# A change to a kernel

A Trainium2 kernel in raw Bass. Each change is traced through the code before it is run; then its result is given, and at the end why.

## The inputs

The reference program's inputs, by name, type and shape:

~~~text
x: float32 [2, 1024, 256]
cond_1024: float32 [2, 256]
L0_cond_router_w: float32 [8, 256]
L0_cond_router_t_w: float32 [8, 256]
L0_cond_router_bias: float32 [8]
L0_cond_sw1: float32 [512, 256]
L0_cond_sw3: float32 [512, 256]
L0_cond_sw2: float32 [256, 512]
L0_cond_rw1: float32 [8, 128, 256]
L0_cond_rw2: float32 [8, 256, 128]
L0_attn_inproj_f: float32 [256, 1024]
L0_attn_conv_w_f: float32 [512, 4]
L0_attn_conv_b_f: float32 [512]
L0_attn_xproj_f: float32 [512, 48]
L0_attn_dt_w_f: float32 [16, 512]
L0_attn_dt_b_f: float32 [512]
L0_attn_Alog_f: float32 [512, 16]
L0_attn_Dp_f: float32 [512]
L0_attn_outproj_f: float32 [512, 256]
L0_attn_inproj_b: float32 [256, 1024]
L0_attn_conv_w_b: float32 [512, 4]
L0_attn_conv_b_b: float32 [512]
L0_attn_xproj_b: float32 [512, 48]
L0_attn_dt_w_b: float32 [16, 512]
L0_attn_dt_b_b: float32 [512]
L0_attn_Alog_b: float32 [512, 16]
L0_attn_Dp_b: float32 [512]
L0_attn_outproj_b: float32 [512, 256]
L0_attn_gate_w: float32 [512, 256]
L0_attn_gate_b: float32 [256]
L0_attn_proj_w: float32 [256, 256]
L0_attn_proj_b: float32 [256]
L0_ffn_phi: float32 [256, 64, 32]
L0_ffn_W: float32 [64, 256, 256]
L0_ffn_b: float32 [64, 256]
~~~

## The kernel

This version passes the check below. Parts that the changes do not touch are left out, as marked.

~~~python
# ... lines 1 to 3 stand in the diff
from concourse import mybir
F32 = mybir.dt.float32
F32R = mybir.dt.float32r
ALU = mybir.AluOpType
ACT = mybir.ActivationFunctionType
AX_X = mybir.AxisListType.X
P = 128
BATCH, SEQ, DM = 2, 1024, 256
TOKENS = BATCH * SEQ
CT = 512
KC = DM // P
SHARED, EXPERTS, EXPERT_H, TOP_K = 512, 8, 128, 2
SU = SHARED // P
UNITS = SU + EXPERTS
def split_products(nc, out, lhs, rhs, first, last):
    for i, (x, y) in enumerate(((0, 0), (0, 1), (1, 0))):
        mm = nc.tensor.matmul(out, lhs[x], rhs[y], start=first and i == 0, stop=last and i == 2)
    return mm
def wait(eng, semaphore, value):
    if isinstance(value, int) and value <= 0:
        return
    eng.wait_ge(semaphore, value)
def moe_phase(nc, a, cond, ahead):
    with ExitStack() as ctx:
# ... lines 28 to 31 left out
        def sem(name):
            return ctx.enter_context(nc.semaphore("moe_" + name))
        NT = TOKENS // P
        CB, NC = SEQ // CT, TOKENS // CT
# ... lines 36 to 93 left out
        def _(sp):
# ... lines 95 to 104 left out
            ahead.load_vectors(sp, a)
            ahead.load_weights(sp, a, 0)
            for c in range(NC):
                b, h = divmod(c, CB)
                if c == 2:
                    for cc in range(KC):
                        sp.wait_ge(stored[0][cc], 16)
                    ahead.load_tokens(sp, cond, 0)
                for cc in range(KC):
                    sp.wait_ge(second_read, KC * c + cc + 1)
                    sp.dma_start(cond[2 * b, :, cc, h * CT:(h + 1) * CT], out_sb[:, cc, :]
                                 ).then_inc(stored[0][cc], 16)
                    sp.wait_ge(turned_back, KC * c + cc + 1)
                    sp.dma_start(cond[2 * b + 1, :, cc, (CB - 1 - h) * CT:(CB - h) * CT], rev_sb[:, cc, :]
# ... lines 119 to 122 left out
        def _(pe):
# ... lines 124 to 138 left out
            def chunk(c, first_chunk=False):
                xs = [[x_s[i][:, k, bass.ds(c * CT, CT)] for i in range(2)] for k in range(KC)]
                def hidden(u):
# ... lines 142 to 158 left out
                    else:
                        for t in range(CT // P):
                            for i in range(2):
                                gates = comb_s[i][:, t, u - SU:u - SU + 1].to_broadcast([P, P])
                                mm = nc.tensor.matmul(factor[:, t * P:(t + 1) * P], gates, ident_s[:],
# ... lines 164 to 188 left out
        def _(act):
            def high(s):
# ... lines 191 to 196 left out
                nc.scalar.activation(part(s, 0), SPLITS[s][0], ACT.Copy).then_inc(high_done, 1)
# ... lines 198 to 200 left out
            nc.scalar.activation(ident_s[:], ident[:], ACT.Copy).then_inc(ident_done, 1)
            act.wait_ge(summed, 1)
            nc.scalar.activation(prob[:], score[:], ACT.Sigmoid).then_inc(probs_done, 1)
            def high_hidden(c, u):
# ... lines 205 to 209 left out
                nc.scalar.activation(hid_s[0][:, u % HB, :], hid[:, u % 2, :], ACT.Copy).then_inc(hid_high, 1)
            def chunk(c, first_chunk=False):
# ... lines 212 to 221 left out
                for cc in range(KC):
# ... lines 223 to 225 left out
                    nc.scalar.activation(out_sb[:, cc, :], second[:, cc, :], ACT.Copy,
# ... lines 227 to 237 left out
        def _(dve):
# ... lines 239 to 244 left out
            nc.vector.tensor_copy(temb_wide[:], temb[:].unsqueeze(3).to_broadcast([P, KC, BATCH, P])
# ... lines 246 to 250 left out
            for b in range(BATCH):
                step = nc.vector.tensor_tensor(score[:, b * TPB:(b + 1) * TPB, :], logits[:, b * TPB:(b + 1) * TPB, :],
                                               t_logit[:, b, :].unsqueeze(1).to_broadcast([P, TPB, EXPERTS]), ALU.add)
# ... lines 254 to 256 left out
            link(nc.vector.tensor_tensor(score[:], prob[:], bias[:].unsqueeze(1).to_broadcast([P, NT, EXPERTS]), ALU.add))
            other = score[:].unsqueeze(2).to_broadcast([P, NT, EXPERTS, EXPERTS])
            own = score[:].unsqueeze(3).to_broadcast([P, NT, EXPERTS, EXPERTS])
            link(nc.vector.tensor_tensor(gt[:], other, own, ALU.is_gt))
            link(nc.vector.tensor_tensor(eq[:], other, own, ALU.is_equal))
            link(nc.vector.tensor_tensor(eq[:], eq[:], tri[:].unsqueeze(1).to_broadcast([P, NT, EXPERTS, EXPERTS]), ALU.mult))
# ... lines 263 to 265 left out
            link(nc.vector.tensor_tensor(comb[:], prob[:], mask[:], ALU.mult))
            link(nc.vector.tensor_reduce(den[:], comb[:], AX_X, ALU.add))
            link(nc.vector.tensor_scalar(big[:], den[:], 1e-9, None, ALU.is_gt))
            link(nc.vector.tensor_scalar(half[:], big[:], -1.0 / TOP_K, 1.0 / TOP_K, ALU.mult, ALU.add))
            link(nc.vector.tensor_scalar(den[:], den[:], 1e-9, None, ALU.add))
            link(nc.vector.reciprocal(rden[:], den[:]))
            link(nc.vector.tensor_tensor(rden[:], rden[:], big[:], ALU.mult))
            link(nc.vector.tensor_tensor(comb[:], comb[:], rden[:].unsqueeze(2).to_broadcast([P, NT, EXPERTS]), ALU.mult))
            link(nc.vector.tensor_tensor(mask[:], mask[:], half[:].unsqueeze(2).to_broadcast([P, NT, EXPERTS]), ALU.mult))
            link(nc.vector.tensor_tensor(comb[:], comb[:], mask[:], ALU.add))
            def chunk(c):
# ... lines 277 to 286 left out
                for u in range(UNITS):
                    dve.wait_ge(first_done, 2 * (UNITS * c + u) + 2)
                    dve.wait_ge(act_done, UNITS * c + u + 1)
                    wait(dve, hid_split, UNITS * c + u - 1)
                    nc.vector.tensor_tensor(hid[:, u % 2, :], act_h[:, u % 2, :], first[:, u % 3, 1, :],
                                            ALU.mult).then_inc(hid_done, 1)
                    if u >= 1:
                        low_hidden(u - 1)
                low_hidden(UNITS - 1)
                for cc in range(KC):
                    dve.wait_ge(second_read, KC * c + cc + 1)
                    wait(dve, stored[1][cc], 16 * c)
                    nc.vector.tensor_copy(rev_sb[:, cc, :], out_sb[:, cc, ::-1]).then_inc(turned_back, 1)
            chunk(0)
            with dve.Fori(1, NC) as c:
                chunk(c)
DIN, NST, DTR, TAPS = 512, 16, 16, 4
DC = DIN // P
GROUPS = 2 * BATCH
HALVES = SEQ // CT
PASSES = 2
Q = DC // PASSES
RG = 4
# ... lines 310 to 316 stand in the diff
IN_AT = (4, 7, 8, 11)
OUT_AT = (13, 15)
X_AT, DT_AT = 19, (21, 23)
CONV_AT = (9, 11, 13, 15)
TANH_AT = (13, 16, 17, 19)
SCALE_AT = (18, 20)
SOFT_AT = (3, 5)
ROWS_AT, NEXT_SOFT_AT = 22, (25, 27)
ADD_TAP_AT = (11, 12, 14, 16)
STEP_AT, NEXT_STEP_AT = 11, 30
TAP_AT = (18, 23, 27, 30)
SILU_AT = (27, 31, 35, 37)
# ... lines 329 to 334 stand in the diff
    def step(k, p):
        return [use for q in range(Q) for use in ((0, ("dt", k, p, q)), (1, ("z", k, p, q)))]
    order = feed(0)
    for k in range(BLOCKS):
        order += step(k, 1)
        if k + 1 < BLOCKS:
            order += [(dc % 2, ("u", k + 1, dc)) for dc in range(DC)]
        if k > 0:
            order += [(cc, ("out", k - 1, cc)) for cc in range(KC)]
        if k + 1 < BLOCKS:
            order += [(0, ("x", k + 1))] + step(k + 1, 0)
    order += [(cc, ("out", BLOCKS - 1, cc)) for cc in range(KC)]
    uses, count = {}, [0, 0]
    for bank, use in order:
        count[bank] += 1
        uses[use] = count[bank]
    return uses
class GateLoads:
    def __init__(self, nc, ctx):
        self.weights = ctx.enter_context(nc.sbuf_tensor("gate_weights", [P, 2 * KC, DM], F32))
        self.bias = ctx.enter_context(nc.sbuf_tensor("gate_bias", [P, KC], F32))
        self.loaded = ctx.enter_context(nc.semaphore("gate_loaded"))
    def load(self, sp, a):
        for dst, name in ((self.weights, "gatew"), (self.bias, "gateb")):
            sp.dma_start(dst[:], a[name]).then_inc(self.loaded, 16)
class FirstLoads:
    def __init__(self, nc, ctx):
        def sb(name, shape):
            return ctx.enter_context(nc.sbuf_tensor("scan_" + name, shape, F32))
        self.inw = sb("inw", [P, KC, 2 * DIN])
        self.xw = sb("xw", [P, DC, DTR + 2 * NST])
        self.dtw = sb("dtw", [DTR, DIN])
        self.vec = sb("vec", [P, 2, DC, NST + TAPS + 3])
        self.xin = sb("xin", [P, KC, CT])
        self.vecs, self.weights, self.xin_in = (ctx.enter_context(nc.semaphore("scan_" + n)) for n in ("vecs", "weights", "xin_in"))
        self.inw_in = [ctx.enter_context(nc.semaphore(f"scan_inw_in{k}")) for k in range(2)]
    def load_weights(self, sp, a, g):
        for k in range(2):
            sp.dma_start(self.inw[:, :, k * DIN:(k + 1) * DIN], a["inw"][g % 2][:, :, k * DIN:(k + 1) * DIN]
                         ).then_inc(self.inw_in[k], 16)
        for dst, name in ((self.xw, "xw"), (self.dtw, "dtw")):
            sp.dma_start(dst[:], a[name][g % 2]).then_inc(self.weights, 16)
    def load_vectors(self, sp, a):
        sp.dma_start(self.vec[:], a["vecs"]).then_inc(self.vecs, 16)
# ... lines 379 to 385 stand in the diff
        def ps(name, shape):
            return ctx.enter_context(nc.psum_tensor("scan_" + name, shape, F32))
        def sem(name):
            return ctx.enter_context(nc.semaphore("scan_" + name))
        inw, xw, dtw, vec, xin = ahead.inw, ahead.xw, ahead.dtw, ahead.vec, ahead.xin
        outw = sb("outw", [P, DC, DM])
        ident = sb("ident", [P, P])
        diag = sb("diag", [P, 2, DC, P])
        neg_a, cw, cb, dtb, dp = (vec[:, :, :, lo:hi] for lo, hi in (
            (0, NST), (NST, NST + TAPS), *((NST + TAPS + j, NST + TAPS + j + 1) for j in range(3))))
        u = sb("u", [P, DC, TAPS - 1 + SEQ])
        uc = sb("uc", [P, UCR, DC, CT])
        first_tap = sb("first_tap", [P, CT])
        th = sb("th", [P, 2, CT])
        thz = sb("thz", [P, Q, CT])
        dbl = sb("dbl", [DTR + 2 * NST, CT])
        delta, du, sz = (sb(n, [P, PASSES, Q, CT]) for n in ("delta", "du", "sz"))
        relu = sb("relu", [P, Q, CT])
        bc = sb("bc", [P, RG, 2, NR, CT])
        dbu = sb("dbu", [P, DBR, Q, CT])
        hc = sb("hc", [P, HCR, CT])
        carry = sb("carry", [P, DC, NST])
        yo = sb("yo", [P, KC, CT])
        ysum = ps("ysum", [P, Q, CT])
        hs = ps("hs", [P, HSR, CT])
        pb = ps("pb", [P, 2, CT])
        vecs, weights, xin_in, inw_in = ahead.vecs, ahead.weights, ahead.xin_in, ahead.inw_in
        outw_in, ident_in = sem("outw_in"), sem("ident_in")
        neg_done, zeroed, diag_done = sem("neg_done"), sem("zeroed"), sem("diag_done")
        bank_ready = [sem(f"bank_ready{i}") for i in range(2)]
        bank_free = [sem(f"bank_free{i}") for i in range(2)]
        u_done, tap_done, tap_added = sem("u_done"), sem("tap_done"), sem("tap_added")
        conv, uc_done, th_done, thz_done = sem("conv"), sem("uc_done"), sem("th_done"), sem("thz_done")
        bc_out = sem("bc_out")
        bc_in = [sem(f"bc_in{r}") for r in range(RG)]
# ... lines 421 to 426 stand in the diff
        USES = bank_uses()
        block = ctx.enter_context(nc.Block())
        def add_tap(engine, eng, k, dc):
            eng.wait_ge(tap_done, DC * k + dc + 1)
            engine.tensor_tensor(uc[:, k % UCR, dc, :], uc[:, k % UCR, dc, :], first_tap[:], ALU.add
                                 ).then_inc(tap_added, 1)
        def steps(engine, eng, k, p):
            w = PASSES * k + p
            for q in range(Q):
                eng.wait_ge(soft, 3 * Q * w + 2 * Q + q + 1)
                engine.tensor_tensor(delta[:, p, q, :], delta[:, p, q, :], relu[:, q, :], ALU.add
                                        ).then_inc(delta_done, 1)
            eng.wait_ge(uc_done, DC * (k + 1))
            for q in range(Q):
                eng.wait_ge(delta_done, Q * w + q + 1)
                engine.tensor_tensor(du[:, p, q, :], delta[:, p, q, :], uc[:, k % UCR, Q * p + q, :], ALU.mult
                                        ).then_inc(du_done, 1)
        @block.sync
        def _(sp):
            def load_outw(g):
                sp.dma_start(outw[:], a["outw"][g % 2]).then_inc(outw_in, 16)
            def rows(k):
                sp.wait_ge(bank_free[0], USES["x", k])
                sp.dma_start(bc_rows[k], dbl[DTR:DTR + 2 * NST, :]).then_inc(bc_out, 16)
# ... lines 451 to 457 stand in the diff
            def store(k):
                g, h = divmod(k, HALVES)
                for cc in range(KC):
                    sp.wait_ge(bank_free[cc], USES["out", k, cc])
                sp.dma_start(y_all[g][:, :, h * CT:(h + 1) * CT], yo[:]).then_inc(yo_stored, 16)
# ... lines 463 to 469 stand in the diff
                    for q in range(Q):
                        sp.wait_ge(bank_ready[0], USES["dt", k, 1, q])
                        sp.wait_ge(bank_ready[1], USES["z", k, 1, q])
                    if h == HALVES - 1:
                        ahead.load_weights(sp, a, g + 1)
                    ahead.load_tokens(sp, cond, k + 1)
                if k > 0:
                    store(k - 1)
                    if h == 0:
                        load_outw(g)
                if k + 1 < BLOCKS:
                    rows(k + 1)
            store(BLOCKS - 1)
            sp.wait_ge(yo_stored, 16 * BLOCKS)
        @block.tensor
        def _(pe):
            def claim(bank, *key):
                wait(pe, bank_free[bank], USES[key] - 1)
            def in_proj(k, dc):
                claim(dc % 2, "u", k, dc)
                if dc == 0:
                    pe.wait_ge(inw_in[0], 16 * (k // HALVES + 1))
# ... lines 492 to 496 left out
            def x_proj(k):
                pe.wait_ge(weights, 32 * (k // HALVES + 1))
                claim(0, "x", k)
                for dc in range(DC):
                    pe.wait_ge(uc_done, DC * k + dc + 1)
                    mm = nc.tensor.matmul(pb[0:DTR + 2 * NST, 0, :], xw[:, dc, :], uc[:, k % UCR, dc, :],
# ... lines 503 to 509 left out
            def z_gate(k, p, q):
                dc = Q * p + q
                claim(1, "z", k, p, q)
                if p == 0 and q == 0:
                    pe.wait_ge(inw_in[1], 16 * (k // HALVES + 1))
                for c in range(KC):
                    mm = nc.tensor.matmul(pb[:, 1, :], inw[:, c, DIN + dc * P:DIN + (dc + 1) * P], xin[:, c, :],
                                          start=(c == 0), stop=(c == KC - 1))
                mm.then_inc(bank_ready[1], 1)
            def dt_z(k, p, q):
                step_size(k, p, q)
                z_gate(k, p, q)
            def out_proj(k, cc, tiles=range(DC)):
                pe.wait_ge(yg_done, DC * k + tiles[-1] + 1)
                if k % HALVES == 0:
                    pe.wait_ge(outw_in, 16 * (k // HALVES + 1))
                claim(cc, "out", k, cc)
                for dc in tiles:
                    mm = nc.tensor.matmul(pb[:, cc, :], outw[:, dc, cc * P:(cc + 1) * P], uc[:, k % UCR, dc, :],
                                          start=(dc == 0), stop=(dc == DC - 1))
                if tiles[-1] == DC - 1:
                    mm.then_inc(bank_ready[cc], 1)
# ... lines 532 to 538 stand in the diff
                        nc.tensor.matmul(ysum[:, q, :], diag[:, k // HALVES % 2, Q * p + q, :], uc[:, k % UCR, Q * p + q, :],
                                         start=False, stop=False)
                    nc.tensor.matmul(ysum[:, q, :], ident[:], hc[:, s % HCR, :],
                                     start=(n == 0), stop=(n == NST - 1)).then_inc(ysum_done, 1)
            for dc in range(DC):
                in_proj(0, dc)
            x_proj(0)
            for q in range(Q):
                step_size(0, 0, q)
            for q in range(Q):
                z_gate(0, 0, q)
            pe.wait_ge(ident_in, 16)
            pe.wait_ge(diag_done, 2 * DC)
            for k in range(BLOCKS):
                for i in range(PASSES * NST):
                    if i in (0, 1):
                        dt_z(k, 1, i)
                    add_states(k, *divmod(i, NST))
                    if k + 1 < BLOCKS and i in IN_AT:
                        in_proj(k + 1, IN_AT.index(i))
                    if k > 0 and i in OUT_AT:
                        out_proj(k - 1, OUT_AT.index(i))
                    if k + 1 < BLOCKS and i == X_AT:
                        x_proj(k + 1)
                    if k + 1 < BLOCKS and i in DT_AT:
                        dt_z(k + 1, 0, DT_AT.index(i))
                    if k + 1 == BLOCKS and i in DT_AT:
                        out_proj(k, DT_AT.index(i), range(Q))
            for cc in range(KC):
                out_proj(BLOCKS - 1, cc, range(Q, DC))
        @block.scalar
        def _(act):
            def conv_in(k, dc):
                v = k // HALVES % 2
                bank = dc % 2
                act.wait_ge(bank_ready[bank], USES["u", k, dc])
                lo = TAPS - 1 + (k % HALVES) * CT
                nc.scalar.activation(u[:, dc, lo:lo + CT], pb[:, bank, :], ACT.Copy).then_inc(u_done, 1)
# ... lines 577 to 581 left out
                nc.scalar.activation(first_tap[:], u[:, dc, lo - TAPS + 1:lo - TAPS + 1 + CT], ACT.Copy,
# ... lines 583 to 587 left out
            def copy_rows(k):
                act.wait_ge(bank_ready[0], USES["x", k])
                wait(act, bc_out, 16 * k)
                nc.scalar.activation(dbl[:], pb[0:DTR + 2 * NST, 0, :], ACT.Copy).then_inc(bank_free[0], 1)
            def soft_in(k, p, q):
                dc = Q * p + q
                w = PASSES * k + p
                act.wait_ge(bank_ready[0], USES["dt", k, p, q])
                bias = dtb[:, k // HALVES % 2, dc]
                wait(act, delta_done, Q * (w - 1) + q + 1)
                wait(act, du_done, Q * (w - PASSES) + q + 1)
                nc.scalar.activation(delta[:, p, q, :], pb[:, 0, :], ACT.Abs, bias=bias).then_inc(soft, 1)
                nc.scalar.activation(relu[:, q, :], pb[:, 0, :], ACT.Relu, bias=bias).then_inc(bank_free[0], 1)
            def gate_tanh(k, p, q):
                act.wait_ge(bank_ready[1], USES["z", k, p, q])
                wait(act, bank_free[1], USES["z", k, p, q] - 1)
                nc.scalar.activation(thz[:, q, :], pb[:, 1, :], ACT.Tanh, scale=0.5).then_inc(thz_done, 1)
            def soft_exp(k, p, q):
                w = PASSES * k + p
                act.wait_ge(soft, 3 * Q * w + 2 * q + 1)
                nc.scalar.activation(delta[:, p, q, :], delta[:, p, q, :], ACT.Exp, scale=-1.0).then_inc(soft, 1)
            def soft_step(k, p, q):
                soft_in(k, p, q)
                gate_tanh(k, p, q)
                soft_exp(k, p, q)
            def soft_ln(k, p):
                w = PASSES * k + p
                for q in range(Q):
                    act.wait_ge(soft, 3 * Q * w + 2 * q + 2)
                    nc.scalar.activation(delta[:, p, q, :], delta[:, p, q, :], ACT.Ln, bias=1.0).then_inc(soft, 1)
            def keep(m):
# ... lines 619 to 629 stand in the diff
                if n == 0:
# ... lines 631 to 637 stand in the diff
                wait(act, yo_stored, 16 * k)
                act.wait_ge(bank_ready[cc], USES["out", k, cc])
                nc.scalar.activation(yo[:, cc, :], pb[:, cc, :], ACT.Copy, scale=0.5).then_inc(bank_free[cc], 1)
            act.wait_ge(vecs, 16)
            act.wait_ge(zeroed, 3)
            nc.scalar.activation(neg_a[:], neg_a[:], ACT.Exp).then_inc(neg_done, 1)
            for dc in range(DC):
                conv_in(0, dc)
                if dc >= 1:
                    conv_tanh(0, dc - 1)
            conv_tanh(0, DC - 1)
            copy_rows(0)
            for q in range(Q):
                soft_in(0, 0, q)
                soft_exp(0, 0, q)
            soft_ln(0, 0)
            act.wait_ge(neg_done, 2)
            for k in range(BLOCKS):
                for i in range(PASSES * NST):
                    decay(k, *divmod(i, NST))
                    if k == 0 and i < Q:
# ... lines 659 to 663 left out
                    if k + 1 < BLOCKS:
# ... lines 665 to 667 left out
                            conv_tanh(k + 1, TANH_AT.index(i))
                    if k > 0 and i in SCALE_AT:
                        scale_out(k - 1, SCALE_AT.index(i))
                    if k + 1 < BLOCKS:
                        if i == ROWS_AT:
                            copy_rows(k + 1)
                        if i in NEXT_SOFT_AT:
                            soft_step(k + 1, 0, NEXT_SOFT_AT.index(i))
                        if i == NEXT_SOFT_AT[-1] + 1:
                            soft_ln(k + 1, 0)
            for cc in range(KC):
                scale_out(BLOCKS - 1, cc)
        @block.gpsimd
        def _(pool):
            def inputs(k, p, n):
                m = PASSES * NST * k + p * NST + n
                if n == 0:
                    pool.wait_ge(du_done, Q * (PASSES * k + p + 1))
                if n % NR == 0 and p == 0:
                    pool.wait_ge(bc_in[n // NR], 16 * (k + 1))
# ... lines 688 to 702 stand in the diff
                if t == 1:
                    dve.wait_ge(tap_added, DC * k + dc + 1)
                else:
                    dve.wait_ge(conv, (TAPS - 2) * (DC * k + dc) + t - 1)
                lo = (k % HALVES) * CT + t
                nc.vector.scalar_tensor_tensor(uc[:, k % UCR, dc, :], u[:, dc, lo:lo + CT],
                                               cw[:, k // HALVES % 2, dc, t:t + 1], uc[:, k % UCR, dc, :],
                                               ALU.mult, ALU.add).then_inc(conv, 1)
            def silu(k, dc):
                dve.wait_ge(th_done, DC * k + dc + 1)
                nc.vector.scalar_tensor_tensor(uc[:, k % UCR, dc, :], th[:, dc % 2, :], 1.0, uc[:, k % UCR, dc, :],
                                               ALU.add, ALU.mult).then_inc(uc_done, 1)
            def gate_in(k, p, q):
                dve.wait_ge(thz_done, Q * (PASSES * k + p) + q + 1)
                wait(dve, yg_done, Q * (PASSES * (k - 1) + p) + q + 1)
                nc.vector.scalar_tensor_tensor(sz[:, p, q, :], thz[:, q, :], 1.0, pb[:, 1, :], ALU.add, ALU.mult
                                               ).then_inc(bank_free[1], 1)
            def gate_out(k, p, q):
                dc = Q * p + q
                dve.wait_ge(ysum_done, UB * k + (p + 1) * NST * Q - Q + q + 1)
                nc.vector.tensor_tensor(uc[:, k % UCR, dc, :], ysum[:, q, :], sz[:, p, q, :], ALU.mult
                                        ).then_inc(yg_done, 1)
            def scan(k, p, n):
                h = k % HALVES
                for q in range(Q):
                    dc = Q * p + q
                    m = PASSES * NST * k + p * NST + n
                    s = m * Q + q
                    dve.wait_ge(da_done, s + 1)
# ... lines 732 to 743 stand in the diff
                wait(dve, ysum_done, s - HCR + 1)
                nc.vector.tensor_tensor(hc[:, s % HCR, :], hs[:, s % HSR, :], bc[:, n // NR, 1, n % NR, :], ALU.mult
                                        ).then_inc(hc_done, 1)
            def between(k, j):
                if k + 1 < BLOCKS:
                    for dc in range(DC):
                        if j - TAP_AT[dc] in range(1, TAPS - 1):
                            tap(k + 1, dc, j - TAP_AT[dc])
                        if j == SILU_AT[dc]:
                            silu(k + 1, dc)
                    if j in NEXT_GATE_AT:
                        gate_in(k + 1, 0, NEXT_GATE_AT.index(j))
                if k == 0 and j in FIRST_GATE_AT:
                    gate_in(0, 0, FIRST_GATE_AT.index(j))
                if j in GATE_AT:
                    gate_in(k, 1, GATE_AT.index(j))
                if k > 0 and j in GATE_OUT_AT:
                    gate_out(k - 1, 1, GATE_OUT_AT.index(j))
                if j - 2 * NST in GATE_OUT_AT:
                    gate_out(k, 0, GATE_OUT_AT.index(j - 2 * NST))
            nc.vector.memset(u[:, :, 0:TAPS - 1], 0.0).then_inc(zeroed, 1)
            dve.wait_ge(vecs, 16)
            nc.vector.tensor_scalar(cw[:], cw[:], 0.5, None, ALU.mult).then_inc(zeroed, 1)
            nc.vector.tensor_scalar(cb[:], cb[:], 0.5, None, ALU.mult).then_inc(zeroed, 1)
            dve.wait_ge(neg_done, 1)
            dve.wait_ge(zeroed, 3)
            nc.vector.tensor_scalar(neg_a[:], neg_a[:], -1.0, None, ALU.mult).then_inc(neg_done, 1)
# ... lines 771 to 778 left out
            for d in range(2):
                for dc in range(DC):
                    nc.vector.tensor_scalar(diag[:, d, dc, :], ident[:], dp[:, d, dc], None, ALU.mult).then_inc(diag_done, 1)
            steps(nc.vector, dve, 0, 0)
            for k in range(BLOCKS):
                for i in range(PASSES * NST):
                    p, n = divmod(i, NST)
                    scan(k, p, n)
                    between(k, 2 * i)
                    for q in range(Q):
                        weigh(k, p, n, q)
                    between(k, 2 * i + 1)
            for q in range(Q):
                gate_out(BLOCKS - 1, 1, q)
# ... lines 793 to 813 left out
def mix_phase(nc, a, y_all, x1_rows, x1_stored, kept, gates):
    xt_s, xm_s = kept["xt_s"], kept["xm_s"]
    with ExitStack() as ctx:
# ... lines 817 to 820 left out
        def sem(name):
            return ctx.enter_context(nc.semaphore("mix_" + name))
        NC, CB = TOKENS // CT, SEQ // CT
        gw, gb, loaded_w = gates.weights, gates.bias, gates.loaded
# ... lines 825 to 849 left out
        def backward(t, k, c):
            b, h = divmod(c, CB)
            lo = b * SEQ + (CB - 1 - h) * CT
            return t[:, k, lo:lo + CT][:, ::-1]
        def piece_low(engine, eng, u):
            b, cc = divmod(u, KC)
# ... lines 856 to 858 left out
        def mix(engine, eng, c):
            for k in range(KC):
                eng.wait_ge(gate_done, KC * c + k + 1)
                eng.wait_ge(dif_done, KC * c + k + 1)
                engine.tensor_tensor(dif[:, c, k, :], dif[:, c, k, :], gate[:, c % 2, k, :], ALU.mult
                                        ).then_inc(mul_done, 1)
            for k in range(KC):
                eng.wait_ge(mul_done, KC * c + k + 1)
                if c >= 2:
                    eng.wait_ge(proj_mm, KC * (c - 1))
                engine.tensor_tensor(y[:, c % 2, k, :], dif[:, c, k, :], backward(yb, k, c), ALU.add
                                        ).then_inc(y_done, 1)
        TG = MT // 2
        block = ctx.enter_context(nc.Block())
        @block.sync
        def _(sp):
            for c in range(NC):
                b, h = divmod(c, CB)
                sp.dma_start(yf[:, :, c * CT:(c + 1) * CT], y_all[2 * b][:, :, h * CT:(h + 1) * CT]
                             ).then_inc(loaded_y[c], 16)
                hb = CB - 1 - h
# ... lines 880 to 885 stand in the diff
                    sp.dma_start(x1[:, :, b * SEQ:(b + 1) * SEQ], a["xT"][:, :, b * SEQ:(b + 1) * SEQ]
                                 ).then_inc(loaded_x[b], 16)
            sp.dma_start(kept["phi"][:], a["phi"][:, :, 0:CT]).then_inc(kept["loaded_phi"], 16)
            for b in range(BATCH):
                for j in range(TG):
                    sp.wait_ge(turn_read[j % 2], b * TG + j // 2 + 1)
                    sp.dma_start(x1_rows[:, b, 2 * j:2 * j + 2, :], turn_sb[:, j % 2, :].rearrange("p (m d) -> p m d", m=2)
                                 ).then_inc(x1_stored[j % 2], 16)
            for q in range(2):
                sp.wait_ge(x1_stored[q], 16 * BATCH * TG // 2)
        @block.tensor
        def _(pe):
            def gate_sums(c):
                pe.wait_ge(loaded_y[c], 2 * 16)
                if c >= 2:
                    pe.wait_ge(gate_done, KC * (c - 1))
                for cc in range(KC):
                    for k in range(2 * KC):
                        rhs = yf[:, k, c * CT:(c + 1) * CT] if k < KC else backward(yb, k - KC, c)
                        mm = nc.tensor.matmul(pg[:, c % 2, cc, :], gw[:, k, cc * P:(cc + 1) * P], rhs,
                                              start=(k == 0), stop=(k == 2 * KC - 1))
# ... lines 907 to 944 left out
        def _(act):
# ... lines 946 to 963 left out
            def turned_out(g):
                b, kind, j = g // (2 * TG), g // TG % 2, g % TG
                act.wait_ge(turned, g + 1)
                if kind == 0:
                    if b or j >= 2:
                        act.wait_ge(x1_stored[j % 2], 16 * (b * TG // 2 + j // 2))
                    nc.scalar.activation(turn_sb[:, j % 2, :], tr[:, g % 2, :], ACT.Copy).then_inc(turn_read[g % 2], 1)
                else:
                    high = nc.scalar.activation(xm_s[0][:, b, 2 * j:2 * j + 2, :],
                                                tr[:, g % 2, :].rearrange("p (m d) -> p m d", m=2), ACT.Copy)
                    if b == 0:
                        wait(act, low_done, j - 1)
                        nc.scalar.activation(whole[:, j % 2, :], tr[:, g % 2, :], ACT.Copy).then_inc(turn_read[g % 2], 1)
                    else:
                        high.then_inc(turn_high, 1)
            def piece_high(u):
                b, cc = divmod(u, KC)
                act.wait_ge(xm_done, u + 1)
                nc.scalar.activation(xt_s[0][:, cc, b, :], xm_t[:, cc, b, :], ACT.Copy).then_inc(xt_high, 1)
# ... lines 983 to 992 left out
            nc.scalar.activation(kept["phi_s"][0][:], kept["phi"][:], ACT.Copy).then_inc(phi_high, 1)
# ... lines 994 to 1032 left out
        def _(dve):
# ... lines 1034 to 1044 left out
            def two_over_sum(b, cc):
# ... lines 1046 to 1048 left out
                nc.vector.tensor_scalar(stat[:, u, 2:3], stat[:, u, 1:2], 2.0, None, ALU.mult).then_inc(sum_inv, 1)
            def threshold(b, ccs):
# ... lines 1051 to 1058 left out
                each(lambda cc, s: nc.vector.tensor_scalar(share[:, cc, :], share[:, cc, :], s[:, 4:5], None, ALU.mult))
                each(lambda cc, s: nc.vector.tensor_tensor_scan(cum[:, cc, :], ones[:], share[:, cc, :], 0.0,
                                                                ALU.mult, ALU.add))
# ... lines 1062 to 1065 left out
                each(lambda cc, s: nc.vector.tensor_tensor_reduce(share[:, cc, :], mag[:, cc, :], cum[:, cc, :], 1.0, 0.0,
                                                                  ALU.mult, ALU.add, s[:, 5:6]))
                each(lambda cc, s: nc.vector.tensor_scalar(s[:, 6:7], below[:, cc, SEQ:SEQ + 1], 3.0e38, s[:, 5:6],
                                                           ALU.mult, ALU.add))
                for cc in ccs:
                    s = stat[:, KC * b + cc, :]
                    nc.vector.scalar_tensor_tensor(xm_t[:, cc, b, :], mag[:, cc, :], s[:, 6:7],
                                                   x1[:, cc, b * SEQ:(b + 1) * SEQ], ALU.is_ge, ALU.mult,
                                                   accum_out=s[:, 7:8]).then_inc(xm_done, 1)
            def half_sum(b):
                for cc in range(KC):
                    dve.wait_ge(xm_done, KC * b + cc + 1)
                    nc.vector.tensor_scalar(kept["half_sum"][:, cc, b:b + 1], stat[:, KC * b + cc, 7:8], 0.5, None, ALU.mult
# ... lines 1079 to 1108 left out
def ffn_phase(nc, a, x1_rows, kept, out):
    xt_s, xm_s, half_sum, phi, phi_s, ident = (kept[n] for n in ("xt_s", "xm_s", "half_sum", "phi", "phi_s", "ident"))
    loaded_phi, phi_split = kept["loaded_phi"], kept["phi_split"]
    with ExitStack() as ctx:
# ... lines 1113 to 1116 left out
        def sem(name):
            return ctx.enter_context(nc.semaphore("ffn_" + name))
# ... lines 1119 to 1187 left out
        def _(pe):
# ... lines 1189 to 1197 left out
            def combine(c, m, last=False):
                if m == 0:
                    pe.wait_ge(y_sb, JT * (c + 1))
                elif last:
# ... lines 1202 to 1204 left out
                bank = (oy, tb)[m % 2] if last else oy
# ... lines 1206 to 1271 left out
            for m in range(MT):
                combine(NCH - 1, m, last=True)
        @block.scalar
        def _(act):
            def turn_out(c, m):
                act.wait_ge(et_turned, 2 * (MT * c + m) + 1)
                wait(act, out_done, MT * (c - 1) + m + 1)
                nc.scalar.activation(et[:, 0, :, m * P:(m + 1) * P], tb[:].rearrange("p (j s) -> p j s", j=JT),
                                     ACT.Copy).then_inc(et_act, 1)
            def chunk(c, final=False):
                for m in range(MT):
                    t = MT * c + m
                    wait(act, diff_done, t - 1)
                    for b in range(BATCH):
                        act.wait_ge(l_done, BATCH * t + b + 1)
                        nc.scalar.activation(lsb[:, m % 2, b, :], lg[:, b, :], ACT.Copy).then_inc(l_copied, 1)
# ... lines 1288 to 1306 left out
                if not final:
                    act.wait_ge(loaded_phi, 16 * (c + 2))
                    act.wait_ge(l_done, BATCH * MT * (c + 1))
                    nc.scalar.activation(phi_s[0][:], phi[:], ACT.Copy).then_inc(phi_high, 1)
# ... lines 1311 to 1320 left out
        def _(dve):
# ... lines 1322 to 1332 left out
            def add_output(c, m, last=False):
                dve.wait_ge(out_done, MT * c + m + 1)
                dve.wait_ge(alpha_done, MT * c + m + 1)
                bank = (oy, tb)[m % 2] if last else oy
                for b in range(BATCH):
                    step = nc.vector.scalar_tensor_tensor(acc[:, m, b, :], acc[:, m, b, :], alpha[:, bass.ds(c, 1), m, b],
                                                          bank[:, b * DM:(b + 1) * DM], ALU.mult, ALU.add)
                step.then_inc(acc_done, 1)
            def chunk(c, first=False, final=False):
# ... lines 1342 to 1367 left out
                for cc in range(KC):
                    nc.vector.tensor_scalar(slots[:, 1, cc, :], sl[:, 1, cc, :], 0.5, half_sum[:, cc, 1:2], ALU.mult, ALU.add
# ... lines 1370 to 1378 left out
                for j in range(JT):
                    dve.wait_ge(y_mm, JT * c + j + 1)
                    bank = oy if j % 2 == 0 else tb
                    nc.vector.tensor_tensor(y[:, j], bank[:].rearrange("p (b e) -> p b e", b=BATCH),
                                            ebias[:, j:j + 1, :].to_broadcast([P, BATCH, DM]), ALU.add
# ... lines 1384 to 1392 left out
            for c in range(1, NCH):
                link(nc.vector.tensor_tensor(den[:], den[:], alpha[:, c], ALU.mult))
                link(nc.vector.tensor_tensor(den[:], den[:], part[:, c], ALU.add))
            link(nc.vector.reciprocal(rden[:], den[:]))
            for m in range(MT):
                add_output(NCH - 1, m, last=True)
                dve.wait_ge(acc_done, MT * (NCH - 1) + m + 1)
                dve.wait_ge(res_loaded[m % 2], 16 * (m // 2 + 1))
                for b in range(BATCH):
                    last = nc.vector.scalar_tensor_tensor(xres[:, m % 2, b, :], acc[:, m, b, :], rden[:, m, b:b + 1],
                                                          xres[:, m % 2, b, :], ALU.mult, ALU.add)
                last.then_inc(res_done, 1)
# ... lines 1405 to 1426 left out
        "rw1T": rows(g["L0_cond_rw1"].transpose(2, 0, 1).reshape(DM, -1)),
        "rw2T": np.ascontiguousarray(g["L0_cond_rw2"].transpose(2, 0, 1)),
    }
def mix_and_ffn(nc, a, y_all, x1_rows, out, gates):
    with ExitStack() as ctx:
        kept = {name: ctx.enter_context(nc.sbuf_tensor(name, shape, F32)) for name, shape in (
            ("ident", [P, P]),
            ("phi", [P, KC, CT]),
            ("half_sum", [P, KC, BATCH]),
        )}
        for name, shape in (("xt_s", [P, KC, BATCH, SEQ]), ("xm_s", [P, BATCH, MT, DM]), ("phi_s", [P, KC, CT])):
            kept[name] = [ctx.enter_context(nc.sbuf_tensor(f"{name}{i}", shape, F32R)) for i in range(2)]
        for name in ("loaded_phi", "phi_split"):
            kept[name] = ctx.enter_context(nc.semaphore(name))
        x1_stored = [ctx.enter_context(nc.semaphore(f"x1_stored{q}")) for q in range(2)]
        mix_phase(nc, a, y_all, x1_rows, x1_stored, kept, gates)
        ffn_phase(nc, a, x1_rows, kept, out)
def build(nc, a, out):
    cond = nc.dram_tensor("cond", [GROUPS, P, KC, SEQ], F32).ap()
    bc_rows = nc.dram_tensor("bc_rows", [GROUPS * HALVES, 2 * NST, CT], F32).ap()
# ... lines 1447 to 1457 stand in the diff
    from concourse.bass_utils import run_bass_kernel_spmd
    arrays = {**moe_inputs(inputs), **mamba_inputs(inputs), **mix_inputs(inputs), **ffn_inputs(inputs), **CONST}
    arrays = {f"in_{k}": np.ascontiguousarray(v) for k, v in arrays.items()}
    nc = bacc.Bacc("TRN2", target_bir_lowering=False, num_devices=1)
    a = {k[3:]: nc.dram_tensor(k, v.shape, F32, kind="ExternalInput").ap() for k, v in arrays.items()}
    out = nc.dram_tensor("out", [BATCH, SEQ, DM], F32, kind="ExternalOutput").ap()
    build(nc, a, out)
    r = run_bass_kernel_spmd(nc, [arrays], core_ids=[0])
    return r.results[0]["out"]
~~~

## The check

Each version is built for the chip and then run in the instruction-level simulator with its race detector on. The run must end, and the outputs must be finite and agree with the reference within bounds. A version can fail by a data race, a semaphore race, a deadlock, NaN or inf, wrong values, a read of memory that it has not written, or a refusal by the build. The simulator fills memory that was never written with NaN and refuses most reads of bytes that still belong to an earlier tile.

## Change 1, to the kernel above

~~~diff
--- before.py
+++ after.py
@@ -1,3 +1,4 @@
+import itertools
 from contextlib import ExitStack
 import numpy as np
 import concourse.bass as bass
@@ -310,7 +311,7 @@
 NR = NST // RG
 UB = PASSES * NST * Q
 BLOCKS = GROUPS * HALVES
-HCR = 9
+HCR = 10
 HSR = 4
 DBR = 3
 UCR = 3
@@ -329,6 +330,20 @@
 GATE_AT, NEXT_GATE_AT = (6, 10), (51, 55)
 FIRST_GATE_AT = (0, 3)
 GATE_OUT_AT = (1, 2)
+def pool_tiles(m):
+    i = m % (PASSES * NST)
+    return (Q - 1,) if i not in (3, 11, 12, 14, 15, 16, 30, 31) else ()
+POOL_LAG = 2
+_POOL = [(s % Q) in pool_tiles(s // Q) for s in range(BLOCKS * UB)]
+POOL_BEFORE = [0, *itertools.accumulate(int(x) for x in _POOL)]
+KEEP_BEFORE = [0, *itertools.accumulate((1 + (len(pool_tiles(m)) == 1)) * (m // (PASSES * NST) % HALVES == 0)
+                                        for m in range(BLOCKS * PASSES * NST))]
+def on_pool(s):
+    return _POOL[s]
+def by_pool(s):
+    return POOL_BEFORE[s]
+def by_dve(s):
+    return s - POOL_BEFORE[s]
 def bank_uses():
     def feed(k):
         return [(dc % 2, ("u", k, dc)) for dc in range(DC)] + [(0, ("x", k))] + step(k, 0)
@@ -379,7 +394,7 @@
     def load_tokens(self, sp, cond, k):
         g, h = divmod(k, HALVES)
         sp.dma_start(self.xin[:], cond[g][:, :, h * CT:(h + 1) * CT]).then_inc(self.xin_in, 16)
-def mamba_phase(nc, a, cond, bc_rows, y_all, ahead, gates):
+def mamba_phase(nc, a, cond, bc_rows, y_all, ahead):
     with ExitStack() as ctx:
         def sb(name, shape):
             return ctx.enter_context(nc.sbuf_tensor("scan_" + name, shape, F32))
@@ -421,6 +436,7 @@
         soft = sem("soft")
         delta_done, du_done = sem("delta_done"), sem("du_done")
         da_done, scan_done, dbu_done, hc_done = sem("da_done"), sem("scan_done"), sem("dbu_done"), sem("hc_done")
+        pool_hc_done = sem("pool_hc_done")
         ysum_done, yg_done = sem("ysum_done"), sem("yg_done")
         yo_stored = sem("yo_stored")
         carried = sem("carried")
@@ -451,7 +467,10 @@
                 sp.wait_ge(bc_out, 16 * (k + 1))
                 for r in range(RG):
                     wait(sp, dbu_done, PASSES * NST * (k - 1) + NST + NR * (r + 1))
-                    wait(sp, hc_done, UB * (k - 1) + Q * (NST + NR * (r + 1)))
+                    last = UB * (k - 1) + Q * (NST + NR * (r + 1))
+                    if k > 0:
+                        wait(sp, hc_done, by_dve(last))
+                        wait(sp, pool_hc_done, by_pool(last))
                     src = bc_rows[k].rearrange("(k r n) t -> r k (n t)", k=2, r=RG)[r]
                     sp.dma_start(bc[:, r].rearrange("p k n t -> p k (n t)"), src.partition_broadcast(P)
                                  ).then_inc(bc_in[r], 16)
@@ -463,7 +482,6 @@
             sp.dma_start(ident[:], a["ident"]).then_inc(ident_in, 16)
             load_outw(0)
             rows(0)
-            gates.load(sp, a)
             for k in range(BLOCKS):
                 g, h = divmod(k, HALVES)
                 if k + 1 < BLOCKS:
@@ -532,7 +550,10 @@
             def add_states(k, p, n):
                 for q in range(Q):
                     s = UB * k + (p * NST + n) * Q + q
-                    pe.wait_ge(hc_done, s + 1)
+                    if on_pool(s):
+                        pe.wait_ge(pool_hc_done, by_pool(s + 1))
+                    else:
+                        pe.wait_ge(hc_done, by_dve(s + 1))
                     if n == 0 and q == 0:
                         wait(pe, yg_done, Q * (PASSES * k + p))
                     if n == NST - 1:
@@ -619,11 +640,17 @@
                 k, i = divmod(m, PASSES * NST)
                 if m >= 0 and k % HALVES == 0:
                     p, n = divmod(i, NST)
-                    act.wait_ge(hc_done, Q * (m + 1))
-                    lo = Q * m % HSR
-                    nc.scalar.activation(carry[:, Q * p:Q * (p + 1), n:n + 1], hs[:, lo:lo + Q, CT - 1:CT], ACT.Copy
-                                         ).then_inc(carried, 1)
-                    act.wait_ge(carried, PASSES * NST * (k // HALVES) + i + 1)
+                    act.wait_ge(scan_done, Q * (m + 1))
+                    own = Q - len(pool_tiles(m))
+                    if own:
+                        lo = Q * m % HSR
+                        nc.scalar.activation(carry[:, Q * p:Q * p + own, n:n + 1], hs[:, lo:lo + own, CT - 1:CT], ACT.Copy
+                                             ).then_inc(carried, 1)
+                    if own < Q:
+                        lo = (Q * m + own) % HCR
+                        nc.scalar.activation(carry[:, Q * p + own:Q * (p + 1), n:n + 1],
+                                             hc[:, lo:lo + Q - own, CT - 1:CT], ACT.Copy).then_inc(carried, 1)
+                    act.wait_ge(carried, KEEP_BEFORE[m + 1])
             def decay(k, p, n):
                 m = PASSES * NST * k + p * NST + n
                 keep(m - HSR // Q)
@@ -631,7 +658,12 @@
                     act.wait_ge(delta_done, Q * (PASSES * k + p + 1))
                 for q in range(Q):
                     s = UB * k + (p * NST + n) * Q + q
-                    wait(act, hc_done, s - HSR + 1)
+                    before = s - HSR
+                    if before >= 0:
+                        if on_pool(before):
+                            act.wait_ge(scan_done, before + 1)
+                        else:
+                            act.wait_ge(hc_done, by_dve(before + 1))
                     nc.scalar.activation(hs[:, s % HSR, :], delta[:, p, q, :], ACT.Exp,
                                          scale=neg_a[:, k // HALVES % 2, Q * p + q, n:n + 1]).then_inc(da_done, 1)
             def scale_out(k, cc):
@@ -688,15 +720,35 @@
                 wait(pool, scan_done, Q * (m - DBR + 1))
                 row = bc[:, n // NR, 0, n % NR, :].unsqueeze(1).to_broadcast([P, Q, CT])
                 nc.gpsimd.tensor_tensor(dbu[:, m % DBR], du[:, p], row, ALU.mult).then_inc(dbu_done, 1)
+            def weigh(m):
+                k, i = divmod(m, PASSES * NST)
+                p, n = divmod(i, NST)
+                tiles = pool_tiles(m)
+                if not tiles:
+                    return
+                s = Q * m + tiles[0]
+                pool.wait_ge(scan_done, Q * (m + 1))
+                if k % HALVES == 0:
+                    pool.wait_ge(carried, KEEP_BEFORE[m + 1])
+                if len(tiles) == 1:
+                    states, row = hc[:, s % HCR, :], bc[:, n // NR, 1, n % NR, :]
+                else:
+                    states = hc[:, s % HCR:s % HCR + Q, :]
+                    row = bc[:, n // NR, 1, n % NR, :].unsqueeze(1).to_broadcast([P, Q, CT])
+                nc.gpsimd.tensor_tensor(states, states, row, ALU.mult).then_inc(pool_hc_done, len(tiles))
             for k in range(BLOCKS):
                 for i in range(PASSES * NST):
                     inputs(k, *divmod(i, NST))
+                    if PASSES * NST * k + i >= POOL_LAG:
+                        weigh(PASSES * NST * k + i - POOL_LAG)
                     if k + 1 < BLOCKS and i in ADD_TAP_AT:
                         add_tap(nc.gpsimd, pool, k + 1, ADD_TAP_AT.index(i))
                     if i == STEP_AT:
                         steps(nc.gpsimd, pool, k, 1)
                     if k + 1 < BLOCKS and i == NEXT_STEP_AT:
                         steps(nc.gpsimd, pool, k + 1, 0)
+            for m in range(BLOCKS * PASSES * NST - POOL_LAG, BLOCKS * PASSES * NST):
+                weigh(m)
         @block.vector
         def _(dve):
             def tap(k, dc, t):
@@ -732,12 +784,17 @@
                     if q == 0:
                         dve.wait_ge(dbu_done, m + 1)
                         if h == 1:
-                            dve.wait_ge(carried, PASSES * NST * (k // HALVES) + p * NST + n + 1)
-                    nc.vector.tensor_tensor_scan(hs[:, s % HSR, :], hs[:, s % HSR, :], dbu[:, m % DBR, q, :],
+                            dve.wait_ge(carried, KEEP_BEFORE[m - PASSES * NST + 1])
+                    if on_pool(s):
+                        wait(dve, ysum_done, s - HCR + 1)
+                    states = hc[:, s % HCR, :] if on_pool(s) else hs[:, s % HSR, :]
+                    nc.vector.tensor_tensor_scan(states, hs[:, s % HSR, :], dbu[:, m % DBR, q, :],
                                                  0.0 if h == 0 else carry[:, dc, n:n + 1], ALU.mult, ALU.add
                                                  ).then_inc(scan_done, 1)
             def weigh(k, p, n, q):
                 s = UB * k + (p * NST + n) * Q + q
+                if on_pool(s):
+                    return
                 dve.wait_ge(scan_done, s + 1)
                 if n % NR == 0 and p == 0 and q == 0:
                     dve.wait_ge(bc_in[n // NR], 16 * (k + 1))
@@ -880,6 +937,7 @@
                 sp.dma_start(yb[:, :, b * SEQ + hb * CT:b * SEQ + (hb + 1) * CT],
                              y_all[2 * b + 1][:, :, hb * CT:(hb + 1) * CT]).then_inc(loaded_y[c], 16)
                 if c == 0:
+                    gates.load(sp, a)
                     for dst, name in ((pw, "projw"), (prb, "projb"), (rv, "temb_T"), (kept["ident"], "ident")):
                         sp.dma_start(dst[:], a[name]).then_inc(loaded_c, 16)
                 if h == 0:
@@ -1447,11 +1505,11 @@
     y_all = nc.dram_tensor("y_all", [GROUPS, P, KC, SEQ], F32).ap()
     x1_rows = nc.dram_tensor("x1_rows", [P, BATCH, MT, DM], F32).ap()
     with ExitStack() as outer:
-        gates = GateLoads(nc, outer)
         with ExitStack() as ctx:
             ahead = FirstLoads(nc, ctx)
             moe_phase(nc, a, cond, ahead)
-            mamba_phase(nc, a, cond, bc_rows, y_all, ahead, gates)
+            mamba_phase(nc, a, cond, bc_rows, y_all, ahead)
+        gates = GateLoads(nc, outer)
         mix_and_ffn(nc, a, y_all, x1_rows, out, gates)
 def kernel(**inputs):
     from concourse import bacc
~~~

### Trace

1. The diff, in order.
- `import itertools`; `HCR` goes from 9 to 10, so SBUF `hc` has ten tiles.
- `pool_tiles`, `POOL_BEFORE`, `KEEP_BEFORE` and `by_pool`/`by_dve` are build-time counts.
- `gates` leaves `mamba_phase`; semaphore `pool_hc_done` is added.
- SP `rows`: the wait before reloading `bc` is split in two.
- PE `add_states`: it waits on one of two semaphores.
- ACT `keep` and `decay`: new waits, and a carry read from `hc`.
- Pool `weigh(m)`, two steps behind `inputs`.
- DVE `scan` writes `hc` for Pool tiles; DVE `weigh` skips them.
- `gates.load` moves into the mix phase, and `GateLoads` is allocated later.

2. Constants: Q=2, NST=16, PASSES=2, UB=64, BLOCKS=8. With i = m%32, q=1 goes to Pool unless i is in {3,11,12,14,15,16,30,31}. Tile s=1 is Pool's: `by_pool(2)`=1, `by_dve(2)`=1. For s=6,7 (i=3) both are DVE's. `by_pool(s+1)` counts Pool tiles through s, and Pool increments by `len(tiles)`=1. Each semaphore has one incrementing engine. The names used are defined above the new functions.

3. Carry counts. `keep(m)` with `own`=1 issues two copies, with `own`=2 one. `KEEP_BEFORE` adds `1 + (len == 1)` in even blocks, which is the same number. m=0 gives 2, m=3 gives 1. DVE in an odd block waits `KEEP_BEFORE[m-31]`, which covers tile m-32. At m=32 that is `KEEP_BEFORE[1]`=2, both copies of m=0. The last two steps of an even block are kept by the first decays of the next block, and block 7 is odd, so none is lost.

4. Is the kept value the unweighted state? ACT waits `scan_done >= Q*(m+1)` and reads `hc` at (2m+1)%10, exactly the scan's `s % HCR`. Pool's in-place multiply waits `carried >= KEEP_BEFORE[m+1]`, after both copies. Own tiles are read at `2m % 4` in `hs`, which DVE does not alter after the scan. Writing `carry` while an older odd-block scan reads it is excluded by the same `scan_done` wait. Closed.

5. Reuse of `hs`. `decay` writes slot s%4 over tile s-4. If that was Pool's, its only DVE reader is the scan, covered by `scan_done, before+1`; otherwise `hc_done, by_dve(before+1)` covers the weigh. ACT's own carry read is behind `act.wait_ge(carried, ...)`. For s=5, before=1 and scan_done 2; for s=10, before=6 and `by_dve(7)`=4 (tiles 0,2,4,6). Correct.

6. Reuse of `hc`. A Pool-tile scan waits `ysum_done >= s-9`, meaning PE consumed tile s-10. PE had waited for Pool's multiply of it, which had waited for ACT's carry read. The DVE weigh has the same wait. No reader of the old tile remains.

7. Reuse of `bc`. Pool's second-row read in `weigh` follows its own `bc_in` wait in an earlier or equal `inputs`. SP's reload waits `by_dve(last)` and `by_pool(last)`, all weighs of the previous block's second pass in group r. Both readers are covered, and `dbu_done` covers the first row.

8. Legality. Pool operands are `hc` and `bc`, both SBUF; the Trainium skill forbids only PSUM to that engine. The scan reads `hs` as its one PSUM tensor with `dbu` in SBUF. Neighbouring Pool instructions touch `dbu`, `delta`, `du`, `uc`, not `hc`. Shapes are [P,CT] throughout, and [P,1,1] or [P,2,1] in `keep`.

9. Can Pool's late weigh close a cycle? First the taps, in an even block. DVE j=19 (i=9) waits for the add of dc 0 at Pool i=11. Before it, Pool does `weigh(9)`, needing scans through 9 (issued) and `keep(9)`, at the head of ACT `decay(11)`. That decay needs DVE weigh(9,0), already before j=19. ACT's `CONV_AT` work at 11 comes after the keep. For dc 1, DVE j=24 needs Pool i=12 and `weigh(10)`, hence ACT `decay(12)`, with weigh(10) complete. For dc 2, j=28 needs Pool i=14, where `weigh(12)` is excluded. For dc 3, DVE j=31 (i=15) needs Pool i=16, where `weigh(14)` is excluded; `weigh(13)` at i=15 needs `decay(15)`, which needs only m=13 results. These close.

10. Bank handoffs at the start. PE i=1 runs `dt_z` after `add_states(0)`, which needs Pool i=2 and `keep(0)` at `decay(2)`. `z_gate(k,1,1)` then claims bank 1, freed at DVE j=6 after scan(3). DVE j=10 waits for ACT i=5, which needs that PE work. Before j=10, scan(5), s=11, needs `ysum_done` of 64k+2. PE has issued tiles 0 and 1 before `dt_z(k,1,1)`, so exactly enough. With ten slots this closes.

11. Later handoffs. DVE j=37 waits for tanh at ACT i=19, whose decay needs m=17 only. PE i=19 needs `weigh(19)`, so ACT `decay(21)`. ACT i=22 `copy_rows` needs PE 19; `keep(20)` precedes it. PE 21 needs `keep(21)` at ACT 23, past copy_rows. PE 23 needs ACT `decay(25)`, whose keep comes before soft_step at 25, which itself needs PE 21. DVE j=51 and j=55 need ACT 25 and 27; scan(27), s=55, needs 46 `ysum` tiles, m=22, done before PE 23's claim. Pool i=30 `steps` need ACT 28. No cycle.

12. Block ends. `gate_out(k,0)` at j=33 needs PE m=15; m=14,15 have no Pool tile and `weigh(13)` ran at Pool i=15. `gate_out` of pass 1 at next j=1 needs m=31; `weigh(29)` ran at Pool i=31, behind ACT `decay(31)`. The tail calls `weigh(254)` and `weigh(255)` return at once. The last `gate_out` pair finds all 512 tiles produced.

13. Gates. Allocation now follows the inner stack's exit and still lives through both later phases. During the scan, 4104 bytes per partition go and 2048 arrive; later phases hold the same total. `gates.load` is reached at c=0 after DMA issues without a wait. `loaded_w` is still `gates.loaded`, reaching 32; its consumers' waits are in left-out lines. The weights, like `yf`, go into space freed by the scan phase, under the same phase boundary.

14. Weighing: the riskiest new access is Pool's in-place multiply of `hc` against ACT's carry read, closed by `pool.wait_ge(carried, KEEP_BEFORE[m + 1])`. On progress, scan(5) against PE i=1 closes with HCR=10. No fault was found; the remaining risk is a cycle through left-out lines. The forecast is a pass.

Verdict before the run: it passes the check (chance of passing: 88 in 100).

### Result

The version failed with a data race.

~~~text
PsumBankConflict: PSUM bank conflict (core 0): Activation READ(scan_hs) and the earlier DVE READ(scan_hs) both use PSUM bank 2, partitions 0-31, and nothing orders them: the earlier instruction is DVE instruction #170 and engine Activation is only synchronized with DVE instructions through #169.
Prior Instruction I-6716 : DVE TensorTensor wait:S[scan_bc_in0]>=16 out=[dt.float32@scan_hc_set:[[5120, 128], [1, 512]]] in=[dt.float32@scan_hs_set:[[2048, 128], [1, 512]], dt.float32@scan_bc_set+2048:[[16384, 128], [1, 512]]] op=AluOpType.mult  update:S[scan_hc_done]++1
Current Instruction I-3231 : ACT Activation wait:S[scan_scan_done]>=2 out=[dt.float32@scan_carry_set:[[64, 128], [1, 1]]] in=[dt.float32@scan_hs_set+511:[[2048, 128], [1, 1]], 0, 1, 0] func=ActivationFunctionType.Copy  update:S[scan_carried]++1
~~~

## Trying a fix

The Activation instruction waiting for `scan_done` 2 is `keep(0)`'s carry copy from `hs` slot 0. The prior DVE multiply, instruction #170, is `weigh(0, 0, 0, 0)`, reading that slot. Activation is synchronized only through #169, and `scan_done` covers both scans of m=0, not the multiply after them. Two reads by different engines still collide in one PSUM bank, as the Trainium skill's page on PSUM states. The change set this off by replacing `act.wait_ge(hc_done, Q * (m + 1))` with a wait on `scan_done`; step 4 checked values only. Every kept m has such an own tile, two where Pool has none. The `hs` copy needs `hc_done` at `by_dve(Q * (m + 1))`, 1 for m=0; the `hc` copy still needs `scan_done`. Waiting in the `own` branch covers all of them.

~~~diff
--- before.py
+++ after.py
@@ -644,4 +644,5 @@
                     own = Q - len(pool_tiles(m))
                     if own:
+                        act.wait_ge(hc_done, by_dve(Q * (m + 1)))
                         lo = Q * m % HSR
                         nc.scalar.activation(carry[:, Q * p:Q * p + own, n:n + 1], hs[:, lo:lo + own, CT - 1:CT], ACT.Copy
~~~

The count covers exactly the DVE multiplies through step m, so every bank read by the `hs` copy is free of DVE. `decay(m + 2)` already asks for the same counts after the keep, so ACT gains no lasting block. Pool's `weigh(m)` now also follows DVE's multiply of m, including `between(2m)`; the printed handoffs at even j need only earlier Pool weighs. Left-out lines and a later fault hidden by this stop are the remaining risk. Chance of passing: 87 in 100.

The patched version passed the check.

The pass confirms that the added `hc_done` wait ends the conflict, and that no fault behind it shows in the check; the patched version was not run on a chip. The patch cures the fault. It also orders more than the bank rule asks: the `hc` copy, issued second, now follows DVE's multiply too, though `hc` is SBUF, and through `carried` so does Pool's `weigh(m)`, in even blocks only. Pool's weighing and the ten slots stay.

## Why change 1 failed

The deciding rule is on the Trainium skill's PSUM page: a ScalarE read and a VectorE read on one bank and quadrant at once raise `PSUM_COLLISION`, and colliding readers mostly get wrong data. Before the change, the `hc_done` wait in `keep` held the carry copy until DVE's multiplies of that step had finished. A run on a chip would be harmed when the reads overlap in time (this kernel was not run there).

The trace in hindsight. Step 4 went wrong. It closed the own tiles with "which DVE does not alter after the scan". That tests only whether the value stays intact, and assumes that two reads of `hs` need no order. Step 8 itself calls `hs` PSUM, so the bank rule applied to the accesses of ACT and DVE alike.

The printed DVE loop calls `scan(k, p, n)` and then `weigh(k, p, n, q)`, which reads `hs` for the tiles that DVE keeps. The removed line `act.wait_ge(hc_done, Q * (m + 1))` named the lost protection.

Step 5 handled slot reuse by `decay`, whose wait for a DVE tile does include the multiply through `hc_done`; `keep` runs before that wait. Step 6 is wrong in one detail where tile s-10 is DVE's, as tile 7 is for s=17: there PE had waited on `hc_done`, not for a multiply by Pool, and the step's conclusion still holds. Step 14 then ranked Pool's access to `hc` as the riskiest and reported no fault. The patched version passed, and no second fault showed.

To carry over. When a change drops an engine's wait for a PSUM tile, or moves it to an earlier semaphore, list every access of another engine to that bank and quadrant that the new wait no longer covers, reads included. An unchanged value does not make reads by two engines of one bank and quadrant safe.
